# A change to a kernel

A Trainium2 kernel in raw Bass. Each change is traced through the code before it is run; then its result is given, and at the end why.

## The inputs

The reference program's inputs, by name, type and shape:

~~~text
x: float32 [8, 64, 512]
ctx_1024: float32 [8, 256, 256]
L0_xattn_Wq: float32 [512, 2048]
L0_xattn_Wk: float32 [256, 2048]
L0_xattn_Wv: float32 [256, 2048]
L0_xattn_Wo: float32 [2048, 512]
L0_xattn_gq: float32 [128]
L0_xattn_gk: float32 [128]
L0_attn_q_w: float32 [2048, 512]
L0_attn_q_b: float32 [2048]
L0_attn_k_w: float32 [2048, 512]
L0_attn_k_b: float32 [2048]
L0_attn_v_w: float32 [2048, 512]
L0_attn_v_b: float32 [2048]
L0_attn_a_w: float32 [16, 512]
L0_attn_a_b: float32 [16]
L0_attn_b_w: float32 [16, 512]
L0_attn_b_b: float32 [16]
L0_attn_og_w: float32 [2048, 512]
L0_attn_o_w: float32 [512, 2048]
L0_attn_o_b: float32 [512]
L0_ffn_gate_w: float32 [32, 512]
L0_ffn_w1: float32 [32, 512, 352]
L0_ffn_w2: float32 [32, 352, 512]
L0_ffn_w3: float32 [32, 512, 352]
L0_ffn_sw1: float32 [512, 704]
L0_ffn_sw2: float32 [704, 512]
L0_ffn_sw3: float32 [512, 704]
~~~

## The kernel

This version passes the check below. Parts that the changes do not touch are left out, as marked.

~~~python
from contextlib import ExitStack
import concourse.bass as bass
from concourse import mybir
ALU = mybir.AluOpType
ACT = mybir.ActivationFunctionType
AX = mybir.AxisListType
F32 = mybir.dt.float32
F32R = mybir.dt.float32r
I32 = mybir.dt.int32
P = 128
LN_EPS = 1e-5
RMS_EPS = 1e-5
L2_EPS = 1e-12
TOP_K = 6
def perceiver_block(nc, x_in, ctx_in, ctxT_in, Wq, Wk, WkT, Wv, Wo, gq, gk,
# ... lines 16 to 29 left out
    RSD = float(P) ** -0.5
    stack = ExitStack()
    with stack:
        def sem(name):
            return stack.enter_context(nc.semaphore(name))
        def sbuf(where, name, shape, dt=F32):
            return where.enter_context(nc.sbuf_tensor(name, shape, dt))
# ... lines 37 to 132 left out
        E = gwT.shape[1]
# ... lines 134 to 138 left out
        MI = E + T * TOP_K // P
        ML = MI + 5
        moe = ExitStack()
# ... lines 142 to 149 left out
        take = sbuf(moe, "take", [P, 2], I32)
        give = sbuf(moe, "give", [P, 2], I32)
        gw_h = sbuf(moe, "gw_h", [P, DC, E], F32R)
        gw_l = sbuf(moe, "gw_l", [P, DC, E], F32R)
        gateT = sbuf(moe, "gateT", [E, T])
        gate = sbuf(moe, "gate", [P, TT, E])
# ... lines 156 to 158 left out
        top_f = sbuf(moe, "top_f", [P, TT, 8])
        hots = sbuf(moe, "hots", [P, 2, TT * TOP_K * E])
        hot = hots[:, 0, :].rearrange("p (t k n) -> p t k n", t=TT, k=TOP_K)
        hotp = hots[:, 1, :].rearrange("p (t k n) -> p t k n", t=TT, k=TOP_K)
        home = hots[:, :, 0:T]
        iota_t = sbuf(moe, "iota_t", [P, T])
        chosen = sbuf(moe, "chosen", [P, TT, E])
        before = sbuf(moe, "before", [P, TT + 1, E])
        chosen4 = sbuf(moe, "chosen4", [P, E, CT])
        pos = sbuf(moe, "pos", [P, TT, E])
        slot_f = sbuf(moe, "slot_f", [P, TT, TOP_K])
        slot_i = sbuf(moe, "slot_i", [P, 3, TT * TOP_K], I32)
        slot_rm = sbuf(moe, "slot_rm", [P, 2, TT * TOP_K])
        iota_e = sbuf(moe, "iota_e", [P, P])
        strict = sbuf(moe, "strict", [P, P])
        part = sbuf(moe, "part", [P, 3])
        part_i = sbuf(moe, "part_i", [P, 3], I32)
        tok_1 = sbuf(moe, "tok_1", [P, TT])
        spare = sbuf(moe, "spare", [P, 1])
        tl_f = sbuf(moe, "tl_f", [P, 2, ML])
        tl = sbuf(moe, "tl", [P, ML], I32)
        wl = sbuf(moe, "wl", [P, ML])
        valid_B = sbuf(moe, "valid_B", [P, P])
        below = sbuf(moe, "below", [P, E])
# ... lines 183 to 192 stand in the diff
        W2 = FC * D
        SEATS = TT * TOP_K * P
        w2_and_lists = sbuf(moe, "w2_and_lists", [P, 2 * W2 + TT * TOP_K * (P + 2 * ML)])
        w2_raw = w2_and_lists[:, 0:4 * W2].rearrange("p (w c d) -> p w c d", w=4, c=FC)
        seat = w2_and_lists[:, 2 * W2:2 * W2 + SEATS].rearrange("p (q n) -> p q n", n=P)
        item = w2_and_lists[:, 2 * W2 + SEATS:].rearrange("p (q a n) -> p q a n", a=2, n=ML)
        y_back = [xn_c, w2_and_lists[:, 4 * W2:4 * W2 + TT * D].rearrange("p (t d) -> p t d", t=TT)]
        moe.close()
        xn_dram = nc.dram_tensor("xn_scratch", [T + P, D], F32)
        y_dram = [nc.dram_tensor(f"y_scratch{k}", [T + P, D], F32) for k in range(2)]
        rk_dram = nc.dram_tensor("rk_scratch", [H, NKV], F32)
        consts = sem("consts")
        x_in_s, ctx_in_s, g_in_s = sem("x_in"), sem("ctx_in_s"), sem("g_in")
        ctxT_arrived = [sem(f"ctxT_arrived{g}") for g in range(4)]
        wk_arrived = [sem(f"wk_arrived{g}") for g in range(4)]
        dve_step = sem("dve_step")
        xn_ready, xT_ps, xT_hi_s, xT_ready = sem("xn_ready"), sem("xT_ps"), sem("xT_hi_s"), sem("xT_ready")
        cT_hi_s, cT_ready, wk_hi_s, wk_ready = sem("cT_hi_s"), sem("cT_ready"), sem("wk_hi_s"), sem("wk_ready")
        k_ps, sqk_ready, sqk_free = sem("k_ps"), sem("sqk_ready"), sem("sqk_free")
        rkT_ready, scratch_io = sem("rkT_ready"), sem("scratch_io")
        small_ps, small_dve, small_hi, small_lo, small_act = (
            sem("small_ps"), sem("small_dve"), sem("small_hi"), sem("small_lo"), sem("small_act"))
        PS_RKT, PS_BETAT, PS_BETA, PS_LOGITST, PS_LOGITS, PS_POS, PS_PREFIX, PS_LIST, PS_TOKENS = 2, 3, 4, 5, 6, 7, 8, 9, 10
        AC_BETA, AC_LOGITS = 1, 2
# ... lines 217 to 246 left out
        d_read, acc_turn, past_loads = sem("d_read"), sem("acc_turn"), sem("past_loads")
# ... lines 248 to 251 left out
        w2_in = [sem("w2_in0"), sem("w2_in1")]
        w13_hi_s, w13_ready = sem("w13_hi_s"), sem("w13_ready")
# ... lines 254 to 256 left out
        hT_ps, hT_ready, d_ps = sem("hT_ps"), sem("hT_ready"), sem("d_ps")
        steps = [0]
        def mm3(out_ap, lh, ll, rh, rl, first=True, last=True):
            nc.tensor.matmul(out_ap, lh, rh, start=first, stop=False)
# ... lines 261 to 309 left out
        def xo_act_weights(e, i):
            if not isinstance(i, int) or i > 0:
# ... lines 312 to 335 left out
        def xo_dve(e, i):
            for t in range(TT):
                e.wait_ge(y_ps, i * TT + (t + 1))
                e.tensor_tensor(x[:, t, :], x[:, t, :], ps[:, YB[t], :], ALU.add).then_inc(x_ready, 1)
        def spans():
            return ((1, 4, 0), (4, 5, 1), (5, 6, 2), (6, 7, 3), (7, HP, None))
        def wo_load(e, W, loads):
# ... lines 343 to 352 left out
            with e.Fori(len(loads) + 1, HP) as i:
                for k in range(2):
                    e.wait_ge(wo_ready, i * 2 + (H + k - 1))
                    e.dma_start(wo_raw[:, k:k + 1, :], Wr[bass.ds(i * 2 + k, 1)].rearrange("h p n -> p h n"))\
                        .then_inc(wo_in[k], 16)
        def wo_act_head(e, i, k):
# ... lines 359 to 362 left out
            e.activation(ao_h[:, k:k + 1, :], aoT[:, bass.ds(i * 2 + k, 1), :], ACT.Copy).then_inc(wo_hi_s, 1)
        def wo_dve_head(e, i, k):
            e.wait_ge(wo_hi_s, i * 2 + (H + k + 1))
            e.tensor_tensor(ao_l[:, k:k + 1, :], aoT[:, bass.ds(i * 2 + k, 1), :], ao_h[:, k:k + 1, :],
# ... lines 367 to 373 left out
        def wo_act(e):
            for a, b, between in spans():
# ... lines 376 to 378 left out
                if between is not None:
                    ex_act_w13(e, between // 2, between % 2, 1, between // 2 + 2)
        def wo_dve(e):
            for a, b, between in spans():
# ... lines 383 to 385 left out
                if between is not None:
                    ex_dve_w13(e, between // 2, between % 2, between + 1, between // 2 + 2)
# ... lines 388 to 391 left out
        def wo_pe_tile(k, t, first=False, last=False):
            tk = slice(t * P, (t + 1) * P)
            return mm3(ps[:, t, :], ao_h[:, k, tk], ao_l[:, k, tk], wo_h[:, k, :], wo_l[:, k, :], first, last)
# ... lines 395 to 397 left out
        def wo_pe_head(e, i, k, first=False):
            wo_pe_wait(e, i, k)
            for t in range(TT):
                m = wo_pe_tile(k, t, first)
            m.then_inc(wo_mm, 1)
        def wo_pe_first(e):
            wo_pe_head(e, 0, 0, first=True)
            wo_pe_head(e, 0, 1)
        def wo_pe(e):
# ... lines 407 to 414 left out
            e.sem_inc(wo_mm, 1)
# ... lines 416 to 458 left out
        def xa_dve_scores(e, i, j):
            bb = slice(2 * j, 2 * j + 2)
            e.wait_ge(s_ps, i * 4 + (j + 1))
            if isinstance(i, int) and i == 0:
# ... lines 463 to 500 left out
        def xa_pe_q(e, p, k):
            if not isinstance(p, int) or p > 0:
# ... lines 503 to 622 left out
        def la_act(e, i, more):
            for n in range(4):
                e.wait_ge(kq_ps, i * 4 + (n + 1))
                bias = kq_b[:, n // 2, bass.ds(i * 2 + n % 2, 1)]
# ... lines 627 to 645 left out
        def la_dve(e, i):
# ... lines 647 to 662 left out
            for g in range(2):
                e.wait_ge(v_ps, i * 2 + (g + 1))
                e.tensor_tensor(vt[:, 2 * g:2 * g + 2, :], ps[:, 4 + g, :].rearrange("p (t n) -> p t n", t=2),
                                v_bias[:, bass.ds(i * 2 * P, 2 * P)].unsqueeze(1).to_broadcast([P, 2, 2 * P]),
                                ALU.add).then_inc(v_biased, 1)
                if g == 0:
# ... lines 669 to 673 left out
                    e.tensor_tensor(v_scale[:, :, :], k_r[:, :, :],
                                    beta[:, :, bass.ds(i * 2, 2)].rearrange("p t h -> p h t"), ALU.mult).then_inc(k_scaled, 1)
# ... lines 676 to 689 left out
            for k in range(2):
                e.wait_ge(o_ps, i * 2 + (k + 1))
                e.wait_ge(q_gated, i * 2 + (k + 1))
                e.tensor_tensor(aoT[:, bass.ds(i * 2 + k, 1), :], ps[:, 4 + k:5 + k, :], sg[:, k:k + 1, :],
                                ALU.mult).then_inc(ao_ready, 1)
        NSH = 2 * TT
# ... lines 696 to 700 left out
            return slice((FC - 1) * P, FF) if c == FC - 1 else slice(c, (FC - 1) * P, FC - 1)
        def item_value(e, row, m, most=1):
            return e.value_load(lst[0:1, row, bass.ds(m, 1)], min_val=0, max_val=most)
        def slot(w):
            return w if isinstance(w, int) else bass.ds(w, 1)
        def ex_up(lh, ll, k, w, ready):
            for n, s in ((0, h1_ps), (1, h3_ps)):
                nc.tensor.wait_ge(w13_ready, ready + (n - 1))
                for c in range(DC):
                    m = mm3(ps[:, 2 * n + k, 0:FF], lh(c), ll(c), w13_h[:, slot(w), n, c, :], w13_l[:, slot(w), n, c, :],
                            c == 0, c == DC - 1)
                m.then_inc(s, 1)
        def ex_hT(e, k, u):
            e.wait_ge(h_ready, u + 1)
            e.wait_ge(hT_ready, u)
            for c in range(FC):
                m = e.transpose(ps[0:FW[c], 5, c * P:(c + 1) * P], h[:, k, fcs(c)], ident[:, :])
            m.then_inc(hT_ps, 1)
        def ex_down(e, k, u, w, landed, bank_free=None):
            e.wait_ge(hT_ready, u + 1)
            if bank_free is not None:
                e.wait_ge(d_read, bank_free)
            e.wait_ge(landed[0], landed[1])
            for c in range(FC):
# ... lines 725 to 734 stand in the diff
        def ex_dve_w13(e, k, n, count, raw):
            e.wait_ge(w13_hi_s, count)
            e.tensor_tensor(w13_l[:, k, n, :, :], w13_raw[:, slot(raw), n, :, :], w13_h[:, k, n, :, :], ALU.subtract).then_inc(w13_ready, 1)
        def ex_act_silu(e, k, u):
            e.wait_ge(h1_ps, u + 1)
            e.activation(h1[:, k, :], ps[:, k, 0:FF], ACT.Silu).then_inc(h1_ready, 1)
        def ex_dve_h(e, k, u):
            e.wait_ge(h1_ready, u + 1)
            e.wait_ge(h3_ps, u + 1)
            e.tensor_tensor(h[:, k, :], h1[:, k, :], ps[:, 2 + k, 0:FF], ALU.mult).then_inc(h_ready, 1)
        def ex_act_hT(e, k, u):
            e.wait_ge(hT_ps, u + 1)
            whole, r = (FC - 1) * P, slice(0, FW[-1])
            e.activation(hT[:, k, 0:FC - 1, :].rearrange("p c n -> p (c n)"), ps[:, 5, 0:whole], ACT.Copy)
            e.activation(hT[r, k, FC - 1, :], ps[r, 5, whole:whole + P], ACT.Copy).then_inc(hT_ready, 1)
        def ex_act_xT(e, m, k):
            e.wait_ge(xeT_ps, m + 1)
            e.activation(xeT_h[:, k, :, :].rearrange("p c n -> p (c n)"), ps[:, 4, :], ACT.Copy).then_inc(xeT_hi_s, 1)
        def ex_dve_xT(e, m, k):
            e.wait_ge(xeT_hi_s, m + 1)
            e.tensor_tensor(xeT_l[:, k, :, :].rearrange("p c n -> p (c n)"), ps[:, 4, :],
                            xeT_h[:, k, :, :].rearrange("p c n -> p (c n)"), ALU.subtract).then_inc(xeT_ready, 1)
        def ex_pe_xT(e, k, n):
            e.wait_ge(xe_in[k], n * 16)
            for c in range(DC):
                last = e.transpose(ps[:, 4, c * P:(c + 1) * P], xe[:, k, strided(c)], ident[:, :])
            last.then_inc(xeT_ps, 1)
        def ex_pe(e, i, k, first=False, last=False):
            m = i * 2 + k
            e.wait_ge(xeT_ready, m + 1)
            if not last:
# ... lines 766 to 772 stand in the diff
            m = i * 2 + k
            ex_act_hT(e, 1 - k, m + (NSH - 1))
            if last:
# ... lines 776 to 787 stand in the diff
            m = i * 2 + k
            if not isinstance(i, int) or i > 0:
                e.wait_ge(acc_done[k], i * 16)
            if give_away:
                e.tensor_copy(give[:, k:k + 1], tl[:, bass.ds(m, 1)]).then_inc(give_ready, 1)
            e.wait_ge(d_ps, m + (NSH + 1))
            e.tensor_scalar(ob[:, k, :], ps[:, 6 + k, :], wl[:, bass.ds(m, 1)], None, ALU.mult).then_inc(d_read, 1)
        def ex_dve_x(e, u):
            e.wait_ge(d_ps, u + 1)
            if u >= TT:
                e.wait_ge(d_read, u - TT + 1)
            e.tensor_tensor(x[:, u % TT, :], x[:, u % TT, :], ps[:, 6 + u % 2, :], ALU.add).then_inc(d_read, 1)
        def ex_dve(e, i, k, ahead=None, last=False):
            m = i * 2 + k
            if last:
                ex_dve_ob(e, ahead, k)
                ex_dve_h(e, k, m + NSH)
                return
            ex_dve_xT(e, m + 1, 1 - k)
            ex_dve_take(e, m + 3, 1 - k)
            if isinstance(i, int) and i == 0:
                ex_dve_x(e, NSH - 2 + k)
            else:
# ... lines 811 to 817 stand in the diff
            e.tensor_copy(take[:, k:k + 1], tl[:, bass.ds(m, 1)]).then_inc(take_ready, 1)
        def ex_gather(e, k):
            e.indirect_dma_start(xe[:, k, :], None, xn_dram.ap(), bass.IndirectOffsetOnAxis(ap=take[:, k:k + 1], axis=0))\
                .then_inc(xe_in[k], 16)
        def ex_scatter(e, k):
            e.indirect_dma_start(y_dram[k].ap(), bass.IndirectOffsetOnAxis(ap=give[:, k:k + 1], axis=0), ob[:, k, :], None,
                                 compute_op=ALU.add).then_inc(acc_done[k], 16)
        def ex_pool_scatter(e, i, k):
            e.wait_ge(give_ready, i * 2 + (k + 1))
            e.wait_ge(d_read, i * 2 + (k + NSH + 1))
            e.sem_inc(acc_turn, 1)
            ex_scatter(e, k)
        def ex_pool(e, i, k):
            m = i * 2 + k
            e.wait_ge(xeT_ps, m + 2)
            e.wait_ge(take_ready, m + 4)
            e.sem_inc(acc_turn, 1)
            ex_gather(e, 1 - k)
            if not isinstance(i, int) or i > 0:
                ex_pool_scatter(e, i - 1, k)
        def load_w13(e, k, n, raw, ap, **cond):
            e.dma_start(w13_raw[:, slot(raw), n, :, :], ap, **cond).then_inc(w13_in[k][n], 16)
        def load_w2(e, k, w, whole_ap, rest_ap, **cond):
            e.dma_start(w2_raw[:, slot(w), 0:FC - 1, :], whole_ap, **cond).then_inc(w2_in[k], 16)
            e.dma_start(w2_raw[0:FW[-1], slot(w), FC - 1, :], rest_ap, **cond).then_inc(w2_in[k], 16)
        w1_r = w1.rearrange("e (p c) f -> e p c f", p=P)
        w3_r = w3.rearrange("e (p c) f -> e p c f", p=P)
# ... lines 845 to 870 stand in the diff
        def turn_ahead(e):
            return e.value_load(lst[0:1, LOADED, ML:ML + 1], min_val=T * TOP_K // P // 2 - 2, max_val=MI // 2 - 2)
        rsm_ready, rq_ready, rms_ready, mx_ready = sem("rsm_ready"), sem("rq_ready"), sem("rms_ready"), sem("mx_ready")
        ln_var_ready, ln_std_ready, rk_sqrt = sem("ln_var_ready"), sem("ln_std_ready"), sem("rk_sqrt")
        lw_r = [w.rearrange("(c p) (h n) -> h p c n", p=P, n=2 * P) for w in (kwT, qwT, vwT, ogwT)]
        block = stack.enter_context(nc.Block())
        @block.sync
        def _(e):
            def load_ctxT(g):
                kv = slice(g * G4, (g + 1) * G4)
                e.dma_start(ctxT[:, :, kv], ctxT_in.rearrange("(c p) n -> p c n", p=P)[:, :, kv]).then_inc(ctxT_arrived[g], 16)
            def load_wk(g):
                kv = slice(g * G4, (g + 1) * G4)
                e.dma_start(wk_raw[:, :, kv], Wk.rearrange("(c p) n -> p c n", p=P)[:, :, kv]).then_inc(wk_arrived[g], 16)
            load_wk(0)
            load_ctxT(0)
            load_ctxT(1)
            e.dma_start(x[:, :, :], x_in.rearrange("(t p) d -> p t d", p=P)).then_inc(x_in_s, 16)
            load_ctxT(2)
            load_ctxT(3)
            e.dma_start(gqk[:, 0:1], gq.rearrange("(p a) -> p a", a=1)).then_inc(g_in_s, 16)
            e.dma_start(gqk[:, 1:2], gk.rearrange("(p a) -> p a", a=1)).then_inc(g_in_s, 16)
            for g in range(1, 4):
                load_wk(g)
            wq_r = Wq.rearrange("(c p) (h n) -> h p c n", p=P, n=2 * P)
# ... lines 896 to 901 left out
            def pair_weights(p):
                e.wait_ge(wq_ready, p)
                e.dma_start(wq_raw[:, :, :], wq_r[bass.ds(p, 1)].rearrange("h p c n -> p (h c) n")).then_inc(wq_in, 16)
                e.wait_ge(wkT_ready, p)
                e.dma_start(wkT_raw[:, :, :], wkT_r[bass.ds(p, 1)].rearrange("h p k c -> p (h k) c")).then_inc(wkT_in, 16)
# ... lines 907 to 915 left out
            def pair_rest(p):
                e.wait_ge(wv_ready, p)
                e.dma_start(wv_raw[:, :, :], wv_r[bass.ds(p, 1)].rearrange("h p c n -> p (h c) n")).then_inc(wv_in, 16)
                for j in range(JB):
                    e.wait_ge(s_ready, p * 4 + (j - 3))
                    for k in range(2):
                        src = rk_r[bass.ds(p, 1), k, j, :]
# ... lines 923 to 927 left out
            def pair_out(p):
                for k in range(2):
                    e.wait_ge(wo_ready, p * 2 + (k - 1))
                    e.dma_start(wo_raw[:, k:k + 1, :], wo_r[bass.ds(p, 1), k].rearrange("h p n -> p h n")).then_inc(wo_in[k], 16)
# ... lines 932 to 954 left out
            with e.Fori(1, HP) as p:
                for n in range(4):
                    e.wait_ge(lw_ready[n], p)
                    e.dma_start(lw_raw[n][:, :, :], lw_r[n][bass.ds(p, 1)].rearrange("h p c n -> p (h c) n"))\
                        .then_inc(lw_in[n], 16)
            def shared_load(k):
                load_w13(e, k, 0, k + 2, w1_r[E + k])
                load_w13(e, k, 1, k + 2, w3_r[E + k])
            def shared_rest():
                for k in range(2):
                    load_w2(e, k, k, w2_r[E + k], w2_t[E + k])
# ... lines 966 to 970 left out
            last_i = last_turn(e)
# ... lines 972 to 981 left out
            with e.Fori(1, last_i - 1) as i:
# ... lines 983 to 985 left out
            for k in range(2):
                for s, n, uses in ((w13_in[k][0], 16, 3 - k), (w13_in[k][1], 16, 3 - k), (w2_in[k], 32, 2)):
                    e.wait_ge(s, last_i * n + uses * n)
                    e.sem_inc(past_loads, 1)
            e.wait_ge(past_loads, 6)
            e.wait_ge(acc_done[0], last_i * 16)
            e.dma_start(y_back[0][:, :, :], y_dram[0].ap()[0:T, :].rearrange("(t p) d -> p t d", p=P)).then_inc(y0_in, 16)
            e.wait_ge(acc_done[1], last_i * 16)
# ... lines 994 to 999 left out
        def _(e):
# ... lines 1001 to 1035 left out
            e.iota(iota_e[:, :], [[1, P]], base=0, channel_multiplier=0, allow_small_or_imprecise_dtypes=True).then_inc(pool_consts, 1)
# ... lines 1037 to 1041 left out
            e.affine_select(out=below[:, :], in_=below[:, :], compare_op=ALU.is_gt, fill=0.0, base=0,
                            pattern=[[CT, E]], channel_multiplier=-1).then_inc(pool_consts, 1)
# ... lines 1044 to 1048 left out
            last_i = last_turn(e)
# ... lines 1050 to 1058 left out
            with e.Fori(2, last_i) as i:
# ... lines 1060 to 1065 left out
        def _(e):
# ... lines 1067 to 1097 left out
            e.wait_ge(small_dve, DV_SSK)
# ... lines 1099 to 1146 left out
            e.wait_ge(small_dve, DV_KQB)
            with e.Fori(0, HP - 1) as i:
                la_act(e, i, True)
            wo_first(e, wo_act_head)
            la_act(e, HP - 1, False)
            wo_act(e)
            e.wait_ge(x_ready, X2)
            e.wait_ge(moe_in, 16)
            e.activation(gw_h[:, :, :], gw_raw[:, :, :], ACT.Copy).then_inc(small_hi, 1)
            layernorm_act_std(e, 2)
            layernorm_act_hi(e, 2)
            e.wait_ge(small_ps, PS_LOGITST)
            e.activation(gateT[:, :], ps[0:E, 4, :], ACT.Copy).then_inc(small_act, 1)
            for u in range(NSH):
                if u >= 1:
                    ex_act_hT(e, (u - 1) % 2, u - 1)
                ex_act_silu(e, u % 2, u)
                if u == 0:
                    e.wait_ge(rt_dve, 1)
                    for t in range(TT):
                        last = e.activation(gate[:, t, :], ps[:, 4, t * E:(t + 1) * E], ACT.Exp, bias=r_small[:, 0, t:t + 1],
                                            accum_out=r_small[:, 1, t:t + 1])
                    last.then_inc(rt_act, 1)
                if u == NSH - 2:
                    last_act = last_turn(e)
# ... lines 1172 to 1179 stand in the diff
            with e.Fori(1, last_act) as i:
                ex_act(e, i, 0)
                ex_act(e, i, 1)
            ex_act(e, last_act, 0)
            ex_act(e, last_act, 1, last=True)
            ex_act_hT(e, 1, last_act * 2 + (NSH + 1))
        @block.vector
        def _(e):
            def ctxT_lo(g):
                kv = slice(g * G4, (g + 1) * G4)
                e.wait_ge(cT_hi_s, g + 1)
                e.tensor_tensor(cT_l[:, :, kv], ctxT[:, :, kv], cT_h[:, :, kv], ALU.subtract).then_inc(cT_ready, 1)
            def sums(g, t):
                e.wait_ge(sqk_ready, g * KT + (t + 1))
                e.tensor_reduce(ssk[:, t, bass.ds(g * 4, 4)], sqk[:, t % 2, :].rearrange("p (h n) -> p h n", n=P),
                                AX.X, ALU.add).then_inc(sqk_free, 1)
            e.sem_inc(sqk_free, 4)
            wk_lo(e, 0)
            ctxT_lo(0)
            ctxT_lo(1)
            for t in range(KT):
                sums(0, t)
                if t in (1, 4):
                    ctxT_lo(2 + t // 4)
                if t == KT // 2 - 1:
# ... lines 1205 to 1209 left out
            e.tensor_tensor(gqk[:, 2:3], gqk[:, 0:1], gqk[:, 1:2], ALU.mult).then_inc(small_dve, 1)
# ... lines 1211 to 1218 left out
            e.sem_inc(small_dve, 1)
# ... lines 1220 to 1223 left out
            e.tensor_scalar(ssk[:, :, :], ssk[:, :, :], RSD, None, ALU.mult).then_inc(small_dve, 1)
# ... lines 1225 to 1255 left out
            e.sem_inc(ao_ready, H)
            xo_dve(e, HP - 1)
            def add_y():
                for t in range(TT):
                    e.wait_ge(y_ps, X1 + t + 1)
                    e.tensor_tensor(x[:, t, :], x[:, t, :], ps[:, t, :], ALU.add).then_inc(x_ready, 1)
                e.wait_ge(x_ready, X2)
            def step(ins):
                steps[0] += 1
                ins.then_inc(dve_step, 1)
                e.wait_ge(dve_step, steps[0])
# ... lines 1267 to 1270 left out
            e.tensor_scalar(kq_b[:, :, :], kq_b[:, :, :], RSD, None, ALU.mult).then_inc(small_dve, 1)
            e.wait_ge(small_ps, PS_BETA)
            step(e.tensor_tensor(sp[:, 0, :].rearrange("p (t h) -> p t h", h=H), ps[:, 5, 0:TT * H].rearrange("p (t h) -> p t h", h=H),
                                 bb_B[:, :].unsqueeze(1).to_broadcast([P, TT, H]), ALU.add))
            e.scalar_tensor_tensor(sp[:, 1, :], sp[:, 0, :], -1.0, sp[:, 0, :], ALU.mult, ALU.min).then_inc(sp_dve, 1)
            e.wait_ge(sp_act, 1)
            e.tensor_scalar(sp[:, 2, :], sp[:, 1, :], 1.0, None, ALU.add).then_inc(sp_dve, 1)
            e.wait_ge(sp_dve, 2)
            step(e.tensor_scalar(sp[:, 4, :], sp[:, 2, :], 1.0, None, ALU.subtract))
            step(e.scalar_tensor_tensor(sp[:, 5, :], sp[:, 4, :], 0.0, sp[:, 1, :], ALU.is_equal, ALU.mult))
# ... lines 1281 to 1285 left out
            step(e.tensor_tensor(sp[:, 4, :], sp[:, 4, :], sp[:, 5, :], ALU.add))
            step(e.scalar_tensor_tensor(beta[:, :, :].rearrange("p t h -> p (t h)"), sp[:, 0, :], 0.0, sp[:, 4, :], ALU.max, ALU.add))
            e.wait_ge(lin_late, 32)
            for t in range(TT):
                e.tensor_tensor(x[:, t, :], x[:, t, :], ob_B[:, :], ALU.add).then_inc(dve_step, 1)
# ... lines 1291 to 1302 left out
            def router():
                lg = ps[:, 4, 0:TT * E].rearrange("p (t n) -> p t n", n=E)
# ... lines 1305 to 1308 left out
                step(e.tensor_tensor(gate[:, :, :], gate[:, :, :], r_small[:, 2, :].unsqueeze(2).to_broadcast([P, TT, E]), ALU.mult))
# ... lines 1310 to 1317 left out
            def choices():
                step(e.tensor_copy(top_f[:, :, :], top_i[:, :, :]))
                e.wait_ge(pool_consts, 8)
                for t in range(TT):
                    e.tensor_tensor(hot[:, t, :, :], iota_e[:, 0:E].unsqueeze(1).to_broadcast([P, TOP_K, E]),
                                    top_f[:, t, 0:TOP_K].unsqueeze(2).to_broadcast([P, TOP_K, E]), ALU.is_equal).then_inc(dve_step, 1)
                steps[0] += TT
                e.wait_ge(dve_step, steps[0])
                for t in range(TT):
                    e.tensor_reduce(chosen[:, t, :], hot[:, t, :, :].rearrange("p k n -> p n k"), AX.X, ALU.add).then_inc(dve_step, 1)
# ... lines 1328 to 1330 left out
                for t in range(TT):
                    step(e.tensor_tensor(before[:, t + 1, :], before[:, t, :], chosen[:, t, :], ALU.add))
                e.tensor_copy(chosen4[:, :, :], before[:, TT, :].unsqueeze(2).to_broadcast([P, E, CT])).then_inc(rt_dve, 1)
            def counts():
                e.wait_ge(small_ps, PS_POS)
                step(e.tensor_copy(pos[:, :, :], ps[:, 4, P:P + TT * E].rearrange("p (t n) -> p t n", n=E)))
                step(e.tensor_copy(cnt[:, 0:1], ps[:, 4, 2 * P:2 * P + 1]))
                step(e.tensor_scalar(part_i[:, 1:2], part_i[:, 0:1], 2, None, ALU.arith_shift_right))
                step(e.tensor_scalar(part_i[:, 2:3], part_i[:, 0:1], CT - 1, 7, ALU.bitwise_and, ALU.arith_shift_left))
                step(e.tensor_copy(part[:, 0:2], part_i[:, 1:3]))
                step(e.tensor_scalar(part[:, 2:3], part[:, 1:2], 0.0, None, ALU.is_equal))
                step(e.tensor_tensor(cnt[:, 1:2], cnt[:, 0:1], part[:, 1:2], ALU.is_gt))
                e.tensor_scalar(valid_B[:, :], ones[:, :], cnt[:, 1:2], None, ALU.mult).then_inc(small_dve, 1)
            def places():
                e.wait_ge(small_ps, PS_PREFIX)
                step(e.tensor_copy(cnt[:, 2:4], ps[:, 4, 2 * P + 1:2 * P + 3]))
                step(e.tensor_copy(start[:, :], ps[:, 4, 2 * P + 3:2 * P + 3 + E]))
                e.tensor_scalar(m_hot[:, :], iota_e[:, 0:ML], cnt[:, 2:3], cnt[:, 1:2], ALU.is_equal, ALU.mult).then_inc(small_dve, 1)
                step(e.scalar_tensor_tensor(pos[:, :, :], start[:, :].unsqueeze(1).to_broadcast([P, TT, E]), float(P),
                                            pos[:, :, :], ALU.mult, ALU.add))
                for t in range(TT):
                    e.tensor_tensor(hotp[:, t, :, :], hot[:, t, :, :], pos[:, t, :].unsqueeze(1).to_broadcast([P, TOP_K, E]),
                                    ALU.mult).then_inc(dve_step, 1)
                steps[0] += TT
                e.wait_ge(dve_step, steps[0])
                step(e.tensor_reduce(slot_f[:, :, :].rearrange("p t k -> p (t k)"), hotp[:, :, :, :].rearrange("p t k n -> p (t k) n"),
                                     AX.X, ALU.add))
                step(e.tensor_copy(slot_i[:, 0, :], slot_f[:, :, :].rearrange("p t k -> p (t k)")))
                step(e.tensor_scalar(slot_i[:, 1, :], slot_i[:, 0, :], P - 1, None, ALU.bitwise_and))
                step(e.tensor_scalar(slot_i[:, 2, :], slot_i[:, 0, :], 7, None, ALU.arith_shift_right))
                step(e.tensor_copy(slot_rm[:, :, :], slot_i[:, 1:3, :]))
            def lists():
                e.wait_ge(small_ps, PS_LIST)
                step(e.memset(lst_f[:, :, :], 0.0))
                step(e.tensor_copy(lst_f[0:1, EXPERT, 0:ML], ps[0:1, 4, LC:LC + ML]))
                step(e.tensor_scalar(lst_j[0:1, 0:ML], ps[0:1, 4, LC + ML:LC + 2 * ML], 1.0 / P, None, ALU.mult))
                step(e.tensor_scalar(lst_f[0:1, EXPERT, ML:ML + 1], cnt[0:1, 3:4], 1.0, None, ALU.subtract))
# ... lines 1368 to 1385 stand in the diff
                    e.tensor_tensor(seat[:, q, :], iota_e[:, :].unsqueeze(1).to_broadcast([P, TOP_K, P]),
                                    slot_rm[:, 0, q].unsqueeze(2).to_broadcast([P, TOP_K, P]), ALU.is_equal).then_inc(dve_step, 1)
                steps[0] += TT
            def items():
                for t in range(TT):
                    q = slice(t * TOP_K, (t + 1) * TOP_K)
                    e.tensor_tensor(item[:, q, 0, :], iota_e[:, 0:ML].unsqueeze(1).to_broadcast([P, TOP_K, ML]),
                                    slot_rm[:, 1, q].unsqueeze(2).to_broadcast([P, TOP_K, ML]), ALU.is_equal).then_inc(dve_step, 1)
                steps[0] += TT
                e.wait_ge(dve_step, steps[0])
                for t in range(TT):
                    q = slice(t * TOP_K, (t + 1) * TOP_K)
                    e.tensor_tensor(item[:, q, 1, :], item[:, q, 0, :],
                                    top_w[:, t, 0:TOP_K].unsqueeze(2).to_broadcast([P, TOP_K, ML]), ALU.mult).then_inc(dve_step, 1)
                steps[0] += TT
                e.wait_ge(dve_step, steps[0])
                for t in range(TT):
                    q = slice(t * TOP_K, (t + 1) * TOP_K)
                    e.tensor_scalar(item[:, q, 0, :], item[:, q, 0, :], tok_1[:, t:t + 1], None, ALU.mult).then_inc(dve_step, 1)
                steps[0] += TT
                e.wait_ge(dve_step, steps[0])
                e.sem_inc(small_dve, 1)
            def tokens():
                e.wait_ge(small_ps, PS_TOKENS)
                rows = ps[:, 4, LC:LC + 2 * ML]
                step(e.tensor_scalar(tl_f[:, 0, :], rows[:, 0:ML], 0.0, spare[:, 0:1], ALU.is_equal, ALU.mult))
                step(e.scalar_tensor_tensor(tl_f[:, 1, :], rows[:, 0:ML], 1.0, tl_f[:, 0, :], ALU.subtract, ALU.add))
                step(e.tensor_copy(wl[:, :], rows[:, ML:2 * ML]))
                e.tensor_copy(tl[:, :], tl_f[:, 1, :]).then_inc(small_dve, 1)
            router_steps = (router, choices, counts, places, lambda: (lists(), seats()), items, tokens)
            for u in range(NSH):
                if u >= 2:
                    ex_dve_x(e, u - 2)
                ex_dve_h(e, u % 2, u)
                if u == NSH - 2:
                    for n in range(2):
                        ex_dve_w13(e, 0, n, 5 + n, 0)
                if u < len(router_steps):
                    router_steps[u]()
                if u == NSH - 2:
                    e.wait_ge(small_dve, DV_TOKENS)
# ... lines 1427 to 1436 stand in the diff
                ex_dve(e, i, 0)
                ex_dve(e, i, 1)
            ahead_i = turn_ahead(e)
            ex_dve(e, last_i, 0, ahead_i)
            e.wait_ge(pool_consts, 9)
            for k in range(2):
                e.tensor_scalar(home[:, k, :], iota_t[:, :], tl_f[:, 1, bass.ds(last_i * 2 + k, 1)], None,
                                ALU.is_equal).then_inc(home_ready, 1)
            ex_dve(e, last_i, 1, ahead_i, last=True)
            for k in range(2):
                ex_dve_ob(e, last_i, k, give_away=False)
            e.wait_ge(y0_in, 16)
            for t in range(TT):
                e.tensor_tensor(x[:, t, :], x[:, t, :], y_back[0][:, t, :], ALU.add).then_inc(y_sum, 1)
            for t in range(TT):
                e.wait_ge(y1_in, 16)
                e.wait_ge(y_sum, t + 1)
                e.tensor_tensor(x[:, t, :], x[:, t, :], y_back[1][:, t, :], ALU.add).then_inc(y_sum, 1)
            for t in range(TT):
                e.wait_ge(last_ps, t + 1)
                e.wait_ge(y_sum, TT + t + 1)
                e.tensor_tensor(x[:, t, :], x[:, t, :], ps[:, t, :], ALU.add).then_inc(out_ready, 1)
        @block.tensor
        def _(e):
            e.wait_ge(consts, 5)
            def keys(g, t, first=False):
                if t % 4 == 0 and first:
# ... lines 1464 to 1468 left out
                for c in range(CC):
                    m = mm3(ps[:, 4 + t % 4, :], cT_h[:, c, tk], cT_l[:, c, tk],
                            wk_h[:, c, bass.ds(g * G4, G4)], wk_l[:, c, bass.ds(g * G4, G4)], c == 0, c == CC - 1)
# ... lines 1472 to 1482 left out
            e.wait_ge(small_dve, DV_RK)
# ... lines 1484 to 1518 left out
            e.sem_inc(wo_mm, H)
# ... lines 1520 to 1536 left out
            for c in range(DC):
                m = mm3(ps[0:E, 4, :], gw_h[:, c, :], gw_l[:, c, :], xT_hi[:, c, :], xT_lo[:, c, :], c == 0, c == DC - 1)
            m.then_inc(small_ps, 1)
            def logits():
                e.wait_ge(small_act, AC_LOGITS)
                for t in range(TT):
                    m = e.transpose(ps[:, 4, t * E:(t + 1) * E], gateT[:, t * P:(t + 1) * P], ident[0:E, 0:E])
                m.then_inc(small_ps, 1)
            def running():
                e.wait_ge(rt_dve, 2)
                e.wait_ge(pool_consts, 8)
                at = slice(P, P + TT * E)
# ... lines 1549 to 1553 left out
            def prefix():
                e.wait_ge(small_dve, DV_VALID)
# ... lines 1556 to 1558 left out
                e.matmul(ps[:, 4, c + 2:c + 2 + E], valid_B[:, :], below[:, :], start=True, stop=True).then_inc(small_ps, 1)
            def order():
                e.wait_ge(small_dve, DV_ORDER)
                for n, at in enumerate((LC, LC + ML, 2 * P)):
                    m = e.matmul(ps[0:1, 4, at:at + ML], part[:, n:n + 1], m_hot[:, :], start=True, stop=True)
                m.then_inc(small_ps, 1)
            def tokens():
                e.wait_ge(small_dve, DV_SEATS)
                for q in range(TT * TOP_K):
                    m = e.matmul(ps[:, 4, LC:LC + 2 * ML], seat[:, q, :], item[:, q, :, :].rearrange("p a n -> p (a n)"),
# ... lines 1569 to 1571 left out
            for u in range(NSH):
                t, w = u % TT, u // TT
                tk = slice(t * P, (t + 1) * P)
                if u >= 2:
                    e.wait_ge(h_ready, u - 1)
                ex_up(lambda c: xT_hi[:, c, tk], lambda c: xT_lo[:, c, tk], u % 2, w, 2 * w + 2)
                if u in router_steps:
                    router_steps[u]()
                if u >= 1:
                    ex_down(e, (u - 1) % 2, u - 1, (u - 1) // TT, (w2_in[(u - 1) // TT], 32),
                            u - 2 if u > 2 else None)
                if u == NSH - 1:
                    last_i = last_turn(e)
                    e.wait_ge(small_dve, DV_TOKENS)
                    ex_pe_xT(e, 0, 1)
                ex_hT(e, u % 2, u)
            ex_pe(e, 0, 0, True)
            ex_pe(e, 0, 1)
            with e.Fori(1, last_i) as i:
                ex_pe(e, i, 0)
                ex_pe(e, i, 1)
            ex_pe(e, last_i, 0)
            ex_pe(e, last_i, 1, last=True)
            def to_tokens(k, t):
                return e.matmul(ps[:, t, :], home[:, k, t * P:(t + 1) * P], ob[:, k, :], start=k == 0, stop=k == 1)
# ... lines 1597 to 1603 stand in the diff
            e.wait_ge(d_read, last_i * 2 + (NSH + 2))
            for t in range(TT):
                to_tokens(1, t).then_inc(last_ps, 1)
def kernel(x, ctx_1024, L0_xattn_Wq, L0_xattn_Wk, L0_xattn_Wv, L0_xattn_Wo, L0_xattn_gq, L0_xattn_gk,
           L0_attn_q_w, L0_attn_q_b, L0_attn_k_w, L0_attn_k_b, L0_attn_v_w, L0_attn_v_b, L0_attn_a_w, L0_attn_a_b,
           L0_attn_b_w, L0_attn_b_b, L0_attn_og_w, L0_attn_o_w, L0_attn_o_b, L0_ffn_gate_w, L0_ffn_w1, L0_ffn_w2,
           L0_ffn_w3, L0_ffn_sw1, L0_ffn_sw2, L0_ffn_sw3):
    import numpy as np
    import concourse.bacc as bacc
    from concourse import mybir
    from concourse.bass_utils import run_bass_kernel_spmd
    x, ctx = np.asarray(x), np.asarray(ctx_1024)
    tokens, ctx = x.reshape(-1, x.shape[-1]), ctx.reshape(-1, ctx.shape[-1])
    w1, w2, w3 = (np.asarray(w) for w in (L0_ffn_w1, L0_ffn_w2, L0_ffn_w3))
    dim, inter = w1.shape[1:]
    halves = np.asarray(L0_ffn_sw1).shape[1] // inter
    def halved(w):
        return np.asarray(w).reshape(dim, halves, inter).transpose(1, 0, 2)
    host = {
        "x_in": tokens, "ctx_in": ctx, "ctxT_in": ctx.T,
        "Wq": L0_xattn_Wq, "Wk": L0_xattn_Wk, "WkT": np.asarray(L0_xattn_Wk).T, "Wv": L0_xattn_Wv, "Wo": L0_xattn_Wo,
        "gq": L0_xattn_gq, "gk": L0_xattn_gk,
        "qwT": np.asarray(L0_attn_q_w).T, "q_b": L0_attn_q_b, "kwT": np.asarray(L0_attn_k_w).T, "k_b": L0_attn_k_b,
        "vwT": np.asarray(L0_attn_v_w).T, "v_b": L0_attn_v_b, "bwT": np.asarray(L0_attn_b_w).T, "b_b": L0_attn_b_b,
        "ogwT": np.asarray(L0_attn_og_w).T, "owT": np.asarray(L0_attn_o_w).T, "o_b": L0_attn_o_b,
# ... lines 1629 to 1643 left out
~~~

## The check

Each version is built for the chip and then run in the instruction-level simulator with its race detector on. The run must end, and the outputs must be finite and agree with the reference within bounds. A version can fail by a data race, a semaphore race, a deadlock, NaN or inf, wrong values, a read of memory that it has not written, or a refusal by the build. The simulator fills memory that was never written with NaN and refuses most reads of bytes that still belong to an earlier tile.

## Change 1, to the kernel above

~~~diff
--- before.py
+++ after.py
@@ -183,10 +183,10 @@
         start = sbuf(moe, "start", [P, E])
         cnt = sbuf(moe, "cnt", [P, 4])
         m_hot = sbuf(moe, "m_hot", [P, ML])
-        EXPERT, LOADED, SLOT, ODD, HIGH, W2SLOT, W2LATE = range(7)
-        lst_f = sbuf(moe, "lst_f", [1, 7, ML + 1])
+        EXPERT, LOADED, SLOT, ODD, FIRST, HELD = range(6)
+        lst_f = sbuf(moe, "lst_f", [1, 6, ML + 1])
         lst_j = sbuf(moe, "lst_j", [1, ML + 1])
-        lst = sbuf(moe, "lst", [1, 7, ML + 1], I32)
+        lst = sbuf(moe, "lst", [1, 6, ML + 1], I32)
         w13_raw = sbuf(moe, "w13_raw", [P, 4, 2, DC, FF])
         w13_h = sbuf(moe, "w13_h", [P, 2, 2, DC, FF], F32R)
         w13_l = sbuf(moe, "w13_l", [P, 2, 2, DC, FF], F32R)
@@ -725,10 +725,8 @@
                 r = slice(0, FW[c])
                 m = e.matmul(ps[:, 6 + k, :], hT[r, k, c, :], w2_raw[r, slot(w), c, :], start=c == 0, stop=c == FC - 1)
             m.then_inc(d_ps, 1)
-        def raw_slot(e, m, k):
-            if isinstance(m, int):
-                return m % 4
-            return item_value(e, HIGH, m) * 2 + k
+        def raw_slot(e, m):
+            return item_value(e, FIRST, m, 3)
         def ex_act_w13(e, k, n, use, raw):
             e.wait_ge(w13_in[k][n], use * 16)
             e.activation(w13_h[:, k, n, :, :], w13_raw[:, slot(raw), n, :, :], ACT.Copy).then_inc(w13_hi_s, 1)
@@ -766,7 +764,7 @@
                 ex_pe_xT(e, 1 - k, i + (k + 1))
             e.wait_ge(h_ready, m + (NSH - 1))
             ex_up(lambda c: xeT_h[:, k, c, :], lambda c: xeT_l[:, k, c, :], k, item_value(e, SLOT, m), m * 2 + 6)
-            ex_down(e, 1 - k, m + (NSH - 1), 1 if first else item_value(e, W2SLOT, m - 1, 3),
+            ex_down(e, 1 - k, m + (NSH - 1), 1 if first else item_value(e, FIRST, m - 1, 3),
                     (w2_in[1], 32) if first else (w2_in[1 - k], i * 32 + (k + 1) * 32), m + (NSH - 2))
             ex_hT(e, k, m + NSH)
         def ex_act(e, i, k, last=False):
@@ -776,12 +774,12 @@
                 ex_act_silu(e, k, m + NSH)
                 return
             odd = item_value(e, ODD, m + 1)
+            raw = None if isinstance(m, int) and m == 0 else raw_slot(e, m + 1)
             ex_act_xT(e, m + 1, 1 - k)
             ex_act_silu(e, k, m + NSH)
             if isinstance(m, int) and m == 0:
                 return
             e.wait_ge(h3_ps, m + odd + NSH)
-            raw = raw_slot(e, m + 1, 1 - k)
             ex_act_w13(e, 1 - k, 0, i + (k + 2), raw)
             ex_act_w13(e, 1 - k, 1, i + (k + 2), raw)
         def ex_dve_ob(e, i, k, give_away=True):
@@ -811,7 +809,7 @@
                 ex_dve_ob(e, i - 1 if ahead is None else ahead, k)
             ex_dve_h(e, k, m + NSH)
             if not isinstance(m, int) or m > 0:
-                raw = raw_slot(e, m + 1, 1 - k)
+                raw = raw_slot(e, m + 1)
                 ex_dve_w13(e, 1 - k, 0, m * 2 + 7, raw)
                 ex_dve_w13(e, 1 - k, 1, m * 2 + 8, raw)
         def ex_dve_take(e, m, k):
@@ -845,26 +843,30 @@
         w2_r = w2[:, 0:(FC - 1) * P, :].rearrange("e (p c) d -> e p c d", p=P)
         w2_t = w2[:, (FC - 1) * P:FF, :]
         def ex_load_w13(e, m, k, before):
-            ex, new, raw = item_value(e, EXPERT, m, E - 1), item_value(e, LOADED, m), raw_slot(e, m, k)
+            ex, new = item_value(e, EXPERT, m, E - 1), item_value(e, LOADED, m)
+            static = isinstance(m, int) and m < 4
+            raw, held = (m, 0) if static else (raw_slot(e, m), item_value(e, HELD, m, 3))
             for n, w in enumerate((w1_r, w3_r)):
-                if not isinstance(m, int) or m >= 2:
+                if not static:
+                    e.wait_ge(w13_ready, m * 2 + (held * 2 + (n - 3)))
+                    e.sem_inc(acc_turn, 1)
+                elif m >= 2:
                     e.wait_ge(w13_ready, m * 2 + (n - 3))
                 e.wait_ge(w13_in[k][n], before * 16)
-                cond = {} if isinstance(m, int) and m < 2 else {"cond": new}
-                load_w13(e, k, n, raw, w[bass.ds(ex, 1)].rearrange("e p c f -> p (e c) f"), **cond)
+                load_w13(e, k, n, raw, w[bass.ds(ex, 1)].rearrange("e p c f -> p (e c) f"), cond=new)
         def ex_load_w2(e, m, k, before):
             ex, new = item_value(e, EXPERT, m, E - 1), item_value(e, LOADED, m)
-            w = m % 4 if isinstance(m, int) else raw_slot(e, m, k)
+            w = m if isinstance(m, int) and m < 4 else raw_slot(e, m)
             if isinstance(m, int) and m < 2:
                 e.wait_ge(d_ps, TT * (m + 1))
             elif isinstance(m, int) and m < 4:
                 e.wait_ge(small_ps, PS_TOKENS)
             else:
-                e.wait_ge(d_ps, m + item_value(e, W2LATE, m, 3) + (NSH - 3))
+                e.wait_ge(d_ps, m + item_value(e, HELD, m, 3) + (NSH - 3))
                 e.sem_inc(acc_turn, 1)
             e.wait_ge(w2_in[k], before * 32)
             load_w2(e, k, w, w2_r[bass.ds(ex, 1)].rearrange("e p c d -> p (e c) d"),
-                    w2_t[bass.ds(ex, 1)].rearrange("e p d -> p (e d)"), **({} if isinstance(m, int) and m < 4 else {"cond": new}))
+                    w2_t[bass.ds(ex, 1)].rearrange("e p d -> p (e d)"), cond=new)
         def last_turn(e):
             e.wait_ge(small_dve, DV_LISTS)
             return e.value_load(lst[0:1, EXPERT, ML:ML + 1], min_val=T * TOP_K // P // 2 - 1, max_val=MI // 2 - 1)
@@ -1172,8 +1174,8 @@
                     ex_act_w13(e, 0, 0, 2, 0)
                     ex_act_w13(e, 0, 1, 2, 0)
             e.wait_ge(h3_ps, NSH)
-            ex_act_w13(e, 1, 0, 2, 1)
-            ex_act_w13(e, 1, 1, 2, 1)
+            ex_act_w13(e, 1, 0, 2, raw_slot(e, 1))
+            ex_act_w13(e, 1, 1, 2, raw_slot(e, 1))
             ex_act_xT(e, 0, 0)
             ex_act(e, 0, 0)
             ex_act(e, 0, 1)
@@ -1368,18 +1370,16 @@
                 step(e.tensor_copy(lst_f[0:1, LOADED, 0:ML], ps[0:1, 4, 2 * P:2 * P + ML]))
                 step(e.tensor_tensor(lst_f[0:1, SLOT, 0:ML], iota_e[0:1, 0:ML], lst_j[0:1, 0:ML], ALU.subtract))
                 step(e.tensor_copy(lst_f[0:1, ODD, 1:ML + 1], lst_j[0:1, 0:ML]))
-                step(e.tensor_copy(lst_f[0:1, HIGH, 0:ML], iota_e[0:1, 0:ML]))
-                step(e.tensor_copy(lst_f[0:1, W2SLOT, 0:ML], lst_f[0:1, SLOT, 0:ML]))
-                step(e.tensor_scalar(lst_f[0:1, W2LATE, 3:ML + 1], lst_j[0:1, 0:ML - 2], 1.0, None, ALU.is_equal))
+                step(e.tensor_copy(lst_f[0:1, FIRST, 0:ML], lst_f[0:1, SLOT, 0:ML]))
+                step(e.tensor_scalar(lst_f[0:1, HELD, 3:ML + 1], lst_j[0:1, 0:ML - 2], 1.0, None, ALU.is_equal))
                 for j in (2, 3):
-                    step(e.scalar_tensor_tensor(lst_f[0:1, W2LATE, 3:ML + 1], lst_j[0:1, j - 1:ML + j - 3], float(j),
-                                                lst_f[0:1, W2LATE, 3:ML + 1], ALU.is_equal, ALU.add))
+                    step(e.scalar_tensor_tensor(lst_f[0:1, HELD, 3:ML + 1], lst_j[0:1, j - 1:ML + j - 3], float(j),
+                                                lst_f[0:1, HELD, 3:ML + 1], ALU.is_equal, ALU.add))
                 step(e.tensor_copy(lst[0:1, :, :], lst_f[0:1, :, :]))
-                step(e.tensor_scalar(lst[0:1, HIGH, 0:ML], lst[0:1, HIGH, 0:ML], 1, None, ALU.arith_shift_right))
-                step(e.tensor_scalar(lst[0:1, W2SLOT, 0:ML], lst[0:1, W2SLOT, 0:ML], 3, None, ALU.bitwise_and))
+                step(e.tensor_scalar(lst[0:1, FIRST, 0:ML], lst[0:1, FIRST, 0:ML], 3, None, ALU.bitwise_and))
                 step(e.tensor_scalar(lst[0:1, EXPERT, ML:ML + 1], lst[0:1, EXPERT, ML:ML + 1], 1, None, ALU.arith_shift_right))
                 step(e.tensor_scalar(lst[0:1, LOADED, ML:ML + 1], lst[0:1, EXPERT, ML:ML + 1], 1, None, ALU.subtract))
-                e.tensor_scalar(lst[0:1, SLOT:HIGH + 1, :], lst[0:1, SLOT:HIGH + 1, :], 1, None, ALU.bitwise_and).then_inc(small_dve, 1)
+                e.tensor_scalar(lst[0:1, SLOT:ODD + 1, :], lst[0:1, SLOT:ODD + 1, :], 1, None, ALU.bitwise_and).then_inc(small_dve, 1)
             def seats():
                 for t in range(TT):
                     q = slice(t * TOP_K, (t + 1) * TOP_K)
@@ -1427,10 +1427,10 @@
                     ex_dve_take(e, 0, 0)
                     ex_dve_take(e, 1, 1)
             last_i = last_turn(e)
-            ex_dve_w13(e, 1, 0, 7, 1)
+            ex_dve_w13(e, 1, 0, 7, raw_slot(e, 1))
             ex_dve_xT(e, 0, 0)
             ex_dve_take(e, 2, 0)
-            ex_dve_w13(e, 1, 1, 8, 1)
+            ex_dve_w13(e, 1, 1, 8, raw_slot(e, 1))
             for m in range(4):
                 ex_dve(e, m // 2, m % 2)
             with e.Fori(2, last_i) as i:
@@ -1597,7 +1597,7 @@
             e.wait_ge(home_ready, 2)
             e.wait_ge(d_read, last_i * 2 + (NSH + 1))
             to_tokens(0, 0)
-            ex_down(e, 1, last_i * 2 + (NSH + 1), item_value(e, W2SLOT, last_i * 2 + 1, 3), (w2_in[1], last_i * 32 + 64),
+            ex_down(e, 1, last_i * 2 + (NSH + 1), item_value(e, FIRST, last_i * 2 + 1, 3), (w2_in[1], last_i * 32 + 64),
                     last_i * 2 + NSH)
             for t in range(1, TT):
                 to_tokens(0, t)
~~~

### Trace

1. The diff, hunk by hunk.
- Rows: `EXPERT, LOADED, SLOT, ODD, FIRST, HELD = range(6)`; `lst_f` and `lst` shrink from 7 rows to 6.
- `raw_slot(e, m)` reads row FIRST for every m.
- `ex_pe`: the w2 slot comes from FIRST.
- `ex_act`, `ex_dve`: the raw slot is FIRST of m+1; on ACT it is loaded before the waits.
- `ex_load_w13`: every load is `cond=new`; non-static m waits `w13_ready` by HELD and adds to `acc_turn`.
- `ex_load_w2`: HELD replaces W2LATE, and every load is conditional.
- ACT and DVE convert item 1 from `raw_slot(e, 1)`.
- `lists()`: HIGH goes, FIRST and HELD are built, and the last mask covers rows `SLOT:ODD + 1`.
- The PE tail uses FIRST.

2. Are all rows written? `memset(lst_f, 0.0)` covers six rows. SLOT[m] = m − j(m), where j is the index of the item inside its expert's run. FIRST copies SLOT before any mask, then `lst` is masked with 3. Items 5,6,7 of one run give j = 0,1,2, SLOT = 5,5,5, FIRST = 1,1,1. The last mask covers rows 2 and 3 only, so FIRST (row 4) keeps two bits and HELD (row 5) is untouched. Each instruction but the last is a `step`, which waits for its own increment; the last raises `small_dve`, and `last_turn` waits for DV_LISTS. Widths agree: `3:ML+1`, `0:ML-2`, `1:ML-1` and `2:ML` are all ML−2 long, and lst_j is read below ML only.

3. What is HELD? HELD[m] = [j(m−3)=1] + [j(m−2)=2] + [j(m−1)=3]. Each term is true only where a run starts at m−4, so HELD counts that run's items after its first, up to 3. Could a run be longer than 4? `part_i` is shifted right by 2 for the expert and masked by CT−1 for the place, so CT is 4. Places are 0 to 3, and HELD fits its bound of 3.

4. Is the write of a raw slot ordered after its last reader? A new item m writes slot m%4. The conversion of item 0 ends with `w13_ready` 5 and 6, so item m gives 2m+5+n. The wait is m*2 + held*2 + n − 3 = 2(m−4+held)+5+n, the DVE subtract of the last item of the run begun at m−4. That subtract follows ACT's copy through `w13_hi_s`, so both readers are done. For m=4, held=1 the value for n=0 is 7, item 1's first half. If m−4 starts no run, the occupant began at m−8 or earlier and ended by m−5; held is 0 and waiting for m−4 suffices. The race is closed by that wait.

5. Static loads: m=2, n=0 waits for 1, and m=3, n=1 waits for 4; these are exactly the shared conversions out of slots 2 and 3. Items 0 and 1 write slots 0 and 1, which the shared load does not use. Static slot m equals FIRST whenever item m is new.

6. Now a non-new item 1, the case the old unconditional load covered. Slot 1 may stay unwritten. The readers are `ex_act_w13(e, 1, 0, 2, raw_slot(e, 1))` and its DVE twin, with FIRST[1] = 0. Slot 0 was loaded by item 0, and ACT already waited for `w13_in[0][n]` at 32 in item 0's conversion, on the same queue. Does a skipped DMA still raise `w13_in[1][n]`? The Trainium skill does not say; the passing code's counts `before * 16` and `last_i * n + uses * n` advance for every item, skipped ones included, so the skip must count. No stall there.

7. The last item can be a pad, where j, LOADED and EXPERT are zero. It then reads slot m%4 without a load. At least T*TOP_K/P items precede it, and wl for it is zero. A residue class that never had a new item would leave a raw slot unwritten; slots 2 and 3 hold shared weights anyway, and slots 0 and 1 are refilled by any new item of their class. Slot 0 is filled by item 0. Slot 1 stays blank only if no item 1, 5, 9, ... starts a run, which is very unlikely over that many items. For w2, slots 0 and 1 hold shared data and 2 and 3 alias `seat`, which is written; finite bytes in each.

8. Is `w13_h` safe under re-conversion? In a run f, f+1, f+2 the matmuls use parity f. Converting f+2 (m = f+1) writes parity f; `odd` = ODD[f+2] = j(f+1)&1 = 1, so `h3_ps` waits for item f+1's second up-projection. The raw data is slot FIRST = f%4, the same weights. Converting f+3 writes the other parity, which the run does not read. In a run of four, converting f+4 again has odd = 1. Values are right, including for j = 2.

9. Could the later w13 wait deadlock? The loop body at 983 to 985 is left out; the end counts (3−k for w13, 2 for w2) fit an order w2(m−1), w13(m+1), w2(m). With held 3, w13(m+1) waits for item m's conversion in `ex_act(m−1)`. That needs w13(m), the x transpose for m, hT of m−2 and the up of m−1. On PE those come after the down of m−3, and the up of m−1 precedes the down of m−2. All those loads are issued earlier, so nothing waits on w13(m+1) itself.

10. w2: d_ps for item m' is m'+NSH+1, and m+held+NSH−3 names item m−4+held, the same formula as before. For m=2,3 the PS_TOKENS wait covers `seat` and `item`. Conditional loads there leave only unread slots, since readers use FIRST.

11. `acc_turn` gains increments from sync; no printed line waits on it, and pool and sync both already raise it. Lines that might use it are partly left out. The `value_load` operands keep max 3, and (m−j)&3 is never negative. Any use of HIGH or W2SLOT in hidden lines cannot be seen.

12. Weighing: no printed line fails. The riskiest new access is the conditional overwrite of `w13_raw` while an older run may still be converted from it; `e.wait_ge(w13_ready, m * 2 + (held * 2 + (n - 3)))` closes it. Remaining doubt lies in the hidden load order and in a blank slot 1 under a pad. The forecast is a pass.

Verdict before the run: it passes the check (chance of passing: 85 in 100).

### Result

The version passed the check. It also gave the right result on a Trainium2 chip.

## Why change 1 passed

A near version read memory that it had not written, or went out of bounds:

~~~text
RuntimeError: Attempt to read data for sbuf tensor w13_raw (id: 142) accessed memory that's potentially conflicting with
  - xn_b (line 36, 
~~~

From that version to this one:

~~~diff
--- before.py
+++ after.py
@@ -1175,6 +1175,6 @@
                     ex_act_w13(e, 0, 1, 2, 0)
             e.wait_ge(h3_ps, NSH)
-            ex_act_w13(e, 1, 0, 2, 1)
-            ex_act_w13(e, 1, 1, 2, 1)
+            ex_act_w13(e, 1, 0, 2, raw_slot(e, 1))
+            ex_act_w13(e, 1, 1, 2, raw_slot(e, 1))
             ex_act_xT(e, 0, 0)
             ex_act(e, 0, 0)
@@ -1428,8 +1428,8 @@
                     ex_dve_take(e, 1, 1)
             last_i = last_turn(e)
-            ex_dve_w13(e, 1, 0, 7, 1)
+            ex_dve_w13(e, 1, 0, 7, raw_slot(e, 1))
             ex_dve_xT(e, 0, 0)
             ex_dve_take(e, 2, 0)
-            ex_dve_w13(e, 1, 1, 8, 1)
+            ex_dve_w13(e, 1, 1, 8, raw_slot(e, 1))
             for m in range(4):
                 ex_dve(e, m // 2, m % 2)
~~~

The weak place is item 1 when it continues item 0's run. `ex_load_w13` now issues every load with `cond=new`, so slot 1 of `w13_raw` is then skipped and can still hold bytes of an older tensor.

ACT and DVE convert item 1 with `raw_slot(e, 1)`. FIRST is `SLOT` (index minus place in the run) masked with 3, so with place 1 it is 1 − 1 = 0. That slot was loaded for item 0. If item 1 starts a run, FIRST is 1 and its load runs.

The near version kept the literal slot 1 in these four calls. Its message names a read of `w13_raw` conflicting with `xn_b`, which is what a skipped load into reused bytes leaves. The message is cut and names no instruction; ACT's copy in `ex_act_w13(e, 1, 0, 2, 1)` is likely the reader. Before the change, `"cond": new` applied only from m = 2, so slot 1 was always loaded.

The deciding rule comes from the code and the message: a slot whose load may be skipped, and that can then still hold bytes of an older tensor, may be read only through the index of a load that ran. On a chip the near version is not run. A non-new item 1 has SLOT 0, so its multiplications would not use that copy.

The trace in hindsight. Step 6 decided it: it took a non-new item 1, found slot 1 possibly unwritten and closed it by FIRST[1] = 0; the near version's message bears that out. The recounts hold: `w13_ready` 7 for m = 4 with held 1, 1 and 4 for the static waits, m − 4 + held in both load waits.

Step 6 inferred from passing counts that a skipped load still raises its semaphore; step 7 called a blank slot 1 under a pad item "very unlikely"; step 9 rested on the left-out loop body. The pass settles the first and third for the checked input. The pad case stays open, since the run does not show whether it arose.

To carry over. When an unconditional load becomes conditional, find every reader that names its slot by a literal and check that it now takes the index of a slot whose load ran, the prologue's conversions included.
